# Softmax denominators kept per octet: double-buffering the group sums between the back stage and the octet normalisation of the attention pipeline

A Trainium2 kernel in raw Bass, reviewed for correctness before it was run.

## The reference

~~~python
import numpy as np
import jax
import jax.numpy as jnp
def _softmax(x, axis=-1):
    return jax.nn.softmax(x, axis=axis)
def _gelu(x):
    return jax.nn.gelu(x, approximate=True)
def _silu(x):
    return jax.nn.silu(x)
def _sigmoid(x):
    return jax.nn.sigmoid(x)
def _layernorm(x, axis=-1, eps=1e-05):
    m = jnp.mean(x, axis=axis, keepdims=True)
    v = jnp.var(x, axis=axis, keepdims=True)
    return (x - m) / jnp.sqrt(v + eps)
def _scatter_add(tgt, idx, src, axis=0):
    return tgt.at[idx].add(src)
def _segment_sum(src, seg, n):
    return jax.ops.segment_sum(src, seg, n)
kernel_name = 'mk_xattn_ffn_d1_seqx_r8_5beb38'
def setup_inputs(seed: int=0):
    np.random.seed(seed)
    _w = jnp.asarray
    def _rec_inputs():
        import jax
        import jax.numpy as jnp
        _rk = jax.random.key(seed)
        x = -0.0003929 + 0.9999 * jax.random.normal(jax.random.fold_in(_rk, 1), (4, 256, 512), jnp.float32)
        _lenS = 256 - jax.random.randint(jax.random.fold_in(_rk, 7), (4,), 0, max(1, 256 // 4) + 1, jnp.int32)
        _lenS2 = 64 - jax.random.randint(jax.random.fold_in(_rk, 8), (4,), 0, max(1, 64 // 4) + 1, jnp.int32)
        _ctx_1024P = jax.random.normal(jax.random.fold_in(_rk, 11), (4, 16, 128), jnp.float32)
        _ctx_1024c = jax.random.dirichlet(jax.random.fold_in(_rk, 511), 0.3 * jnp.ones((16,), jnp.float32), (4, 64))
        _ctx_1024t = jnp.einsum('bsk,bkd->bsd', _ctx_1024c, _ctx_1024P)
        _ctx_1024t = _ctx_1024t * jax.lax.rsqrt(jnp.mean(jnp.square(_ctx_1024t)) + 1e-12) * 0.953939
        ctx_1024 = -1.39393e-06 + 0.999914 * (_ctx_1024t + 0.3 * jax.random.normal(jax.random.fold_in(_rk, 611), (4, 64, 128), jnp.float32))
        _validS = jnp.arange(256)[None, :] < _lenS[:, None]
        _validS2 = jnp.arange(64)[None, :] < _lenS2[:, None]
        _causal = jnp.tril(jnp.ones((256, 256), dtype=bool))
        mask_SxS2_ff0 = jnp.where(jnp.ones((256, 64), dtype=bool), 0.0, -1000000000.0).astype(jnp.float32)
        return (x, ctx_1024, mask_SxS2_ff0)
    x, ctx_1024, mask_SxS2_ff0 = _rec_inputs()
    def _L0_xattn_setup():
        import math
        import jax, jax.numpy as jnp
        import numpy as np
        N_HEADS = 32
        N_KV_HEADS = 8
        N_REP = N_HEADS // N_KV_HEADS
        HEAD_DIM = 512 // N_HEADS
        key = jax.random.key(seed)
        kq, kk, kv = jax.random.split(key, 3)
        B, S, T = (2, 256, 256)
        q = jax.random.normal(kq, (B, S, N_HEADS * HEAD_DIM), dtype=jnp.float32)
        k = jax.random.normal(kk, (B, T, N_KV_HEADS * HEAD_DIM), dtype=jnp.float32)
        v = jax.random.normal(kv, (B, T, N_KV_HEADS * HEAD_DIM), dtype=jnp.float32)
        mask = jnp.zeros((S, T), dtype=jnp.float32)
        return {'q': q, 'k': k, 'v': v, 'start_pos': 0, 'mask': mask}
    _L0_xattn_all = _L0_xattn_setup()
    _L0_xattn_in = {k: v for k, v in _L0_xattn_all.items() if k in ()}
    del _L0_xattn_all
    def _L0_ffn_setup():
        import jax, jax.numpy as jnp
        import numpy as np
        BS = 128
        FP8_MAX = 448.0
        def act_quant(x):
            T, K = x.shape
            xb = x.reshape(T, K // BS, BS)
            amax = jnp.max(jnp.abs(xb), axis=-1)
            scale = amax / FP8_MAX + 1e-12
            xq = (xb / scale[:, :, None]).reshape(T, K)
            return (xq, scale)
        def linear_dsv3(x, wq, w_scale):
            T, K = x.shape
            N = wq.shape[0]
            xq, xs = act_quant(x)
            xdq = (xq.reshape(T, K // BS, BS) * xs[:, :, None]).reshape(T, K)
            wdq = (wq.reshape(N // BS, BS, K // BS, BS) * w_scale[:, None, :, None]).reshape(N, K)
            return xdq @ wdq.T
        key = jax.random.key(seed)
        ks = jax.random.split(key, 4)
        DIM, INTER = (512, 1792)
        def make_qweight(k, n, m):
            w = jax.random.normal(k, (n, m), dtype=jnp.float32) * 0.02
            wb = w.reshape(n // BS, BS, m // BS, BS)
            amax = jnp.max(jnp.abs(wb), axis=(1, 3))
            scale = amax / FP8_MAX + 1e-12
            wq = (wb / scale[:, None, :, None]).reshape(n, m)
            return (wq, scale)
        x = jax.random.normal(ks[0], (2, 128, DIM), dtype=jnp.float32)
        w1, w1_scale = make_qweight(ks[1], INTER, DIM)
        w3, w3_scale = make_qweight(ks[2], INTER, DIM)
        w2, w2_scale = make_qweight(ks[3], DIM, INTER)
        return {'x': x, 'w1': w1, 'w1_scale': w1_scale, 'w3': w3, 'w3_scale': w3_scale, 'w2': w2, 'w2_scale': w2_scale}
    _L0_ffn_all = _L0_ffn_setup()
    _L0_ffn_in = {k: v for k, v in _L0_ffn_all.items() if k in ('w1', 'w1_scale', 'w3', 'w3_scale', 'w2', 'w2_scale')}
    del _L0_ffn_all
    return {'x': x, 'ctx_1024': ctx_1024, 'mask_SxS2_ff0': mask_SxS2_ff0, 'L0_ffn_w1': _L0_ffn_in['w1'], 'L0_ffn_w1_scale': _L0_ffn_in['w1_scale'], 'L0_ffn_w3': _L0_ffn_in['w3'], 'L0_ffn_w3_scale': _L0_ffn_in['w3_scale'], 'L0_ffn_w2': _L0_ffn_in['w2'], 'L0_ffn_w2_scale': _L0_ffn_in['w2_scale']}
def reference(x, ctx_1024, mask_SxS2_ff0, L0_ffn_w1, L0_ffn_w1_scale, L0_ffn_w3, L0_ffn_w3_scale, L0_ffn_w2, L0_ffn_w2_scale):
    import jax
    import jax.numpy as jnp
    def _L0_xattn_ref(q, k, v, start_pos, mask):
        import math
        import jax, jax.numpy as jnp
        import numpy as np
        N_HEADS = 32
        N_KV_HEADS = 8
        N_REP = N_HEADS // N_KV_HEADS
        HEAD_DIM = 512 // N_HEADS
        b, s, _ = q.shape
        t = k.shape[1]
        xq = q.reshape(b, s, N_KV_HEADS, N_REP, HEAD_DIM)
        xk = k.reshape(b, t, N_KV_HEADS, HEAD_DIM)
        xv = v.reshape(b, t, N_KV_HEADS, HEAD_DIM)
        scores = jnp.einsum('bsgrd,btgd->bgrst', xq, xk) / math.sqrt(HEAD_DIM)
        scores = scores + mask
        probs = jax.nn.softmax(scores.astype(jnp.float32), axis=-1).astype(q.dtype)
        out = jnp.einsum('bgrst,btgd->bsgrd', probs, xv)
        return out.reshape(b, s, N_HEADS * HEAD_DIM)
    def _L0_ffn_ref(x, w1, w1_scale, w3, w3_scale, w2, w2_scale):
        import jax, jax.numpy as jnp
        import numpy as np
        BS = 128
        FP8_MAX = 448.0
        def act_quant(x):
            T, K = x.shape
            xb = x.reshape(T, K // BS, BS)
            amax = jnp.max(jnp.abs(xb), axis=-1)
            scale = amax / FP8_MAX + 1e-12
            xq = (xb / scale[:, :, None]).reshape(T, K)
            return (xq, scale)
        def linear_dsv3(x, wq, w_scale):
            T, K = x.shape
            N = wq.shape[0]
            xq, xs = act_quant(x)
            xdq = (xq.reshape(T, K // BS, BS) * xs[:, :, None]).reshape(T, K)
            wdq = (wq.reshape(N // BS, BS, K // BS, BS) * w_scale[:, None, :, None]).reshape(N, K)
            return xdq @ wdq.T
        B, S, D = x.shape
        xf = x.reshape(-1, D)
        g = linear_dsv3(xf, w1, w1_scale)
        u = linear_dsv3(xf, w3, w3_scale)
        h = jax.nn.silu(g) * u
        y = linear_dsv3(h, w2, w2_scale)
        return y.reshape(B, S, D)
    x = x + _L0_xattn_ref(_layernorm(x, axis=-1), ctx_1024, ctx_1024, 0, mask_SxS2_ff0)
    x = x + _L0_ffn_ref(_layernorm(x, axis=-1), L0_ffn_w1, L0_ffn_w1_scale, L0_ffn_w3, L0_ffn_w3_scale, L0_ffn_w2, L0_ffn_w2_scale)
    return x
_drawn_inputs = setup_inputs
def setup_inputs(seed=0):
    import zlib
    import numpy as np
    out = dict(_drawn_inputs(seed))
    spreads = {'mask_SxS2_ff0': (0.0, 0.649)}
    factors = {'L0_ffn_w1_scale': 8.0, 'L0_ffn_w3_scale': 8.0, 'L0_ffn_w2_scale': 8.0}
    for name, (base, spread) in spreads.items():
        noise = np.random.default_rng([zlib.crc32(name.encode()), seed]).standard_normal(out[name].shape)
        drawn = base * np.exp(spread * noise) if base else spread * noise
        out[name] = jnp.asarray(drawn.astype(out[name].dtype))
    for name, factor in factors.items():
        out[name] = (out[name] * factor).astype(out[name].dtype)
    return out
~~~

## The kernel before

This version failed with a data race:

~~~text
RaceCondition: Single-core race (core 0)
READ(sum8) without proper synchronization with prior op WRITE(sum8) which is DVE instruction #45, but this READ is only synchronized with DVE instructions through #44.
Prior Instruction I-1620 : DVE TensorTensor wait:S[dve_link]>=R[DVE_tmp_1617] out=[dt.float32@sum8_set:[[16, 128], [1, 8]]] in=[dt.float32@sum16_set:[[32, 128], [1, 8]], dt.float32@sum16_set+8:[[32, 128], [1, 8]]] op=AluOpType.add  update:S[e_summed]++1
Current Instruction I-1622 : DVE Reciprocal wait:S[e_summed]>=R[DVE_tmp_1555] out=[dt.float32@inv8_set:[[16, 128], [1, 16]]] in=[dt.float32@sum8_set:[[16, 128], [1, 16]]]  update:S[dve_link]++1
~~~

~~~python
from contextlib import ExitStack
import numpy as np
import concourse.bass as bass
from concourse import mybir
F32 = mybir.dt.float32
F32R = mybir.dt.float32r
I32 = mybir.dt.int32
ALU = mybir.AluOpType
ACT = mybir.ActivationFunctionType
AX = mybir.AxisListType
P = 128
B, S, T, D, INTER = 4, 256, 64, 512, 1792
OCTS = D // P
GROUPS = 8
HALVES = T // 32
TB = S // 32
BLOCK = 2 * S
CHUNKS = INTER // P
STEPS = CHUNKS // 2
SLOTS = 3 * STEPS
UNITS = 3 * CHUNKS
RING = 7
STAGE = 3
AHEAD = 3
SEEDS = 3
EPS = 1e-5
RSQRT_MAGIC = float(0x5F3759DF)
FRONT = [5 + 3 * g // 2 for g in range(GROUPS)]
def group_in(slot, shift):
    return FRONT.index(slot - shift) if slot - shift in FRONT else None
def build(nc, xq, xr, kd, vd, mask, sel, scales, w1, w3, w2, out):
    with ExitStack() as ctx:
        def sb(name, shape, dt=F32):
            return ctx.enter_context(nc.sbuf_tensor(name, shape, dt))
        def sem(name):
            return ctx.enter_context(nc.semaphore(name))
        x_q = sb("x_q", [P, OCTS, S])
        res = [sb(f"res{k}", [P, OCTS, BLOCK]) for k in range(2)]
        xn_hi = [sb(f"xn_hi{k}", [P, OCTS, BLOCK], F32R) for k in range(2)]
        xn_lo = [sb(f"xn_lo{k}", [P, OCTS, BLOCK], F32R) for k in range(2)]
        q_split = sb("q_split", [P, 2, OCTS, S], F32R)
        k_raw = sb("k_raw", [P, GROUPS * HALVES, P])
        v_raw = sb("v_raw", [P, GROUPS * HALVES, P])
        k_hi = sb("k_hi", [P, GROUPS * HALVES, P], F32R)
        k_lo = sb("k_lo", [P, GROUPS * HALVES, P], F32R)
        v_hi = sb("v_hi", [P, GROUPS * HALVES, P], F32R)
        v_lo = sb("v_lo", [P, GROUPS * HALVES, P], F32R)
        mask_raw = sb("mask_raw", [P, S])
        mask_split = sb("mask_split", [P, S], F32R)
        sel_raw = sb("sel_raw", [P, HALVES, P])
        sel_r = sb("sel_r", [P, HALVES, P], F32R)
        ones = sb("ones", [P, P])
        zeros = sb("zeros", [P, BLOCK], mybir.dt.bfloat16)
        fsum = sb("fsum", [P, 2, S])
        fsum1 = sb("fsum1", [P, S])
        xc = [sb(f"xc{k}", [P, OCTS, S]) for k in range(2)]
        xsq = sb("xsq", [P, OCTS, S])
        var8 = sb("var8", [P, TB])
        shifted = sb("shifted", [P, TB], I32)
        rs8 = sb("rs8", [P, TB])
        newton = sb("newton", [P, TB])
        rstd = sb("rstd", [P, S])
        max16 = sb("max16", [P, HALVES, TB])
        max8 = sb("max8", [P, TB])
        max_rows = sb("max_rows", [P, S])
        shifted_s = sb("shifted_s", [P, 2, HALVES, S])
        e = sb("e", [P, 2, HALVES, S])
        e_hi = sb("e_hi", [P, 2, HALVES, S], F32R)
        e_lo = sb("e_lo", [P, 2, HALVES, S], F32R)
        sum16 = sb("sum16", [P, 2, HALVES, TB])
        sum8 = sb("sum8", [P, 2, TB])
        inv8 = sb("inv8", [P, 2, TB])
        inv_rows = sb("inv_rows", [P, S])
        att = sb("att", [P, S])
        w_raw = sb("w_raw", [P, STAGE, 4, P])
        w_hi = sb("w_hi", [P, RING, 4, P], F32R)
        w_lo = sb("w_lo", [P, RING, 4, P], F32R)
        scl = sb("scl", [P, CHUNKS + 1, 3, 4])
        th = sb("th", [P, BLOCK])
        tg = sb("tg", [P, BLOCK])
        h = sb("h", [P, 2, BLOCK])
        h_hi = sb("h_hi", [P, 2, BLOCK], F32R)
        h_lo = sb("h_lo", [P, 2, BLOCK], F32R)
        bank = [ctx.enter_context(nc.psum_tensor(f"bank{k}", [P, BLOCK], F32)) for k in range(8)]
        y_ps, g_ps, u_ps = bank[0:4], bank[4], bank[5]
        mean_ps = bank[7][:, S:2 * S]
        s_banks = {True: [bank[6], g_ps], False: [bank[6], bank[6]]}
        a_banks = {True: [bank[7], u_ps], False: [bank[7], bank[7]]}
        in_const = sem("in_const")
        in_xq = sem("in_xq")
        in_xr = [sem(f"in_xr{k}") for k in range(2)]
        in_k = sem("in_k")
        in_v = sem("in_v")
        in_w = [sem(f"in_w{k}") for k in range(STAGE)]
        out_done = sem("out_done")
        const_set = sem("const_set")
        const_act = sem("const_act")
        mask_done = sem("mask_done")
        scl_done = sem("scl_done")
        dve_link = sem("dve_link")
        ln_sum = sem("ln_sum")
        ln_stat = sem("ln_stat")
        ln_xc = sem("ln_xc")
        ln_sq = sem("ln_sq")
        ln_xn = sem("ln_xn")
        q_hi_done = sem("q_hi_done")
        q_lo_done = sem("q_lo_done")
        k_hi_done = sem("k_hi_done")
        k_lo_done = sem("k_lo_done")
        v_hi_done = sem("v_hi_done")
        v_lo_done = sem("v_lo_done")
        s_done = sem("s_done")
        s_taken = sem("s_taken")
        e_done = sem("e_done")
        e_hi_done = sem("e_hi_done")
        e_lo_done = sem("e_lo_done")
        e_summed = sem("e_summed")
        pv_done = sem("pv_done")
        a_taken = sem("a_taken")
        res_done = sem("res_done")
        xn_hi_done = sem("xn_hi_done")
        xn_lo_done = sem("xn_lo_done")
        wd_done = sem("wd_done")
        w_hi_done = sem("w_hi_done")
        w_lo_done = sem("w_lo_done")
        g_done = sem("g_done")
        u_done = sem("u_done")
        y_step = sem("y_step")
        th_done = sem("th_done")
        tg_done = sem("tg_done")
        h_done = sem("h_done")
        h_hi_done = sem("h_hi_done")
        h_lo_done = sem("h_lo_done")
        y_taken = sem("y_taken")
        GU0, Y0 = 1, 2
        LINKS_LN = 1 + 1 + 4 + 3 * SEEDS + 1 + 1
        LINKS = 2 * LINKS_LN + GROUPS * 4 + OCTS * 2
        def chunk(blk, i, j):
            return CHUNKS * blk + STEPS * i + j
        def unit_ahead(blk, i, slot):
            u = UNITS * blk + SLOTS * i + slot + AHEAD
            return u, not (isinstance(u, int) and u >= 2 * UNITS)
        block = ctx.enter_context(nc.Block())
        @block.sync
        def _(sp):
            def load_query(b):
                if b > 0:
                    sp.wait_ge(ln_xc, 2 * b - 1)
                sp.dma_start(x_q[:, :, :], xq[b, :, :, :]).then_inc(in_xq, 16)
            def load_keys_values(b):
                if b > 0:
                    sp.wait_ge(k_lo_done, b)
                sp.dma_start(k_raw[:, :, :], kd[b, :, :, :]).then_inc(in_k, 16)
                if b > 0:
                    sp.wait_ge(v_lo_done, b)
                sp.dma_start(v_raw[:, :, :], vd[b, :, :, :]).then_inc(in_v, 16)
            def load_residual(b):
                sp.dma_start(res[b // 2][:, :, (b % 2) * S:(b % 2 + 1) * S], xr[b, :, :, :])\
                  .then_inc(in_xr[b // 2], 16)
            def load_unit(u):
                n, kind = u % UNITS // 3, u % 3
                if u >= STAGE:
                    sp.wait_ge(w_lo_done, u - STAGE + 1)
                sp.dma_start(w_raw[:, u % STAGE, :, :], [w1, w3, w2][kind][n, :, :, :])\
                  .then_inc(in_w[u % STAGE], 16)
            def store_block(blk):
                for o in range(OCTS):
                    sp.wait_ge(y_taken, OCTS * blk + o + 1)
                    sp.dma_start(out[blk, :, o, :], res[blk][:, o, :]).then_inc(out_done, 16)
            load_query(0)
            load_keys_values(0)
            sp.dma_start(mask_raw[:, :], mask).then_inc(in_const, 16)
            sp.dma_start(sel_raw[:, :, :], sel).then_inc(in_const, 16)
            sp.dma_start(scl[:, :, :, :], scales).then_inc(in_const, 16)
            load_residual(0)
            load_residual(1)
            for u in range(AHEAD):
                load_unit(u)
            load_query(1)
            load_keys_values(1)
            load_residual(2)
            load_residual(3)
            load_query(2)
            load_keys_values(2)
            for u in range(AHEAD, 2 * UNITS):
                load_unit(u)
                if u == SLOTS:
                    load_query(3)
                    load_keys_values(3)
                if u == UNITS + 2 * STAGE:
                    store_block(0)
            store_block(1)
            sp.wait_ge(out_done, 16 * 2 * OCTS)
        @block.tensor
        def _(pe):
            def stat(count):
                pe.wait_ge(ln_sum, count)
                pe.matmul(mean_ps, ones[:, :], fsum1[:, :], start=True, stop=True).then_inc(ln_stat, 1)
            def scores(b, g, two):
                n = GROUPS * b + g
                if g == 0:
                    pe.wait_ge(k_hi_done, b + 1)
                    pe.wait_ge(k_lo_done, b + 1)
                    pe.wait_ge(q_hi_done, b + 1)
                pe.wait_ge(q_lo_done, n + 1)
                if g >= (2 if two else 1):
                    pe.wait_ge(s_taken, n - (1 if two else 0))
                dst = s_banks[two][g % 2]
                q = q_split[:, g % 2, g // 2, :]
                for half in range(HALVES):
                    d, k = dst[:, half * S:(half + 1) * S], HALVES * g + half
                    pe.matmul(d, sel_r[:, half, :], mask_split[:, :], start=True, stop=False)
                    pe.matmul(d, k_hi[:, k, :], q, start=False, stop=False)
                    last = pe.matmul(d, k_lo[:, k, :], q, start=False, stop=True)
                last.then_inc(s_done, 1)
            def values(b, g, two):
                n, o = GROUPS * b + g, g // 2
                if g == 0:
                    pe.wait_ge(v_hi_done, b + 1)
                    pe.wait_ge(v_lo_done, b + 1)
                if g % 2 == 0 and o >= (2 if two else 1):
                    pe.wait_ge(a_taken, OCTS * b + o - (1 if two else 0))
                pe.wait_ge(e_hi_done, n + 1)
                pe.wait_ge(e_lo_done, n + 1)
                d = a_banks[two][o % 2][:, 0:S]
                for half in range(HALVES):
                    k = HALVES * g + half
                    hi, lo = e_hi[:, g % 2, half, :], e_lo[:, g % 2, half, :]
                    pe.matmul(d, v_hi[:, k, :], hi, start=(g % 2 == 0 and half == 0), stop=False)
                    pe.matmul(d, v_hi[:, k, :], lo, start=False, stop=False)
                    last = pe.matmul(d, v_lo[:, k, :], hi, start=False, stop=(g % 2 == 1 and half == HALVES - 1))
                last.then_inc(pv_done, 1)
            def attention(b, slot, two):
                if slot == 0:
                    stat(4 * b + 1)
                if slot == 2:
                    stat(4 * b + 2)
                g = group_in(slot, -1)
                if g is not None:
                    scores(b, g, two)
                g = group_in(slot, 2)
                if g is not None:
                    values(b, g, two)
                if slot == 18:
                    stat(4 * b + 3)
                if slot == 20:
                    stat(4 * b + 4)
            def hidden_half(blk, i, j, kind):
                n, ring = chunk(blk, i, j), (3 * j + kind) % RING
                pe.wait_ge(w_hi_done, 3 * n + kind + 1)
                pe.wait_ge(w_lo_done, 3 * n + kind + 1)
                if j > 0:
                    pe.wait_ge([tg_done, h_done][kind], n)
                dst = [g_ps, u_ps][kind]
                for o in range(OCTS):
                    hi, lo = xn_hi[blk][:, o, :], xn_lo[blk][:, o, :]
                    pe.matmul(dst[:, :], w_hi[:, ring, o, :], hi, start=(o == 0), stop=False)
                    pe.matmul(dst[:, :], w_hi[:, ring, o, :], lo, start=False, stop=False)
                    last = pe.matmul(dst[:, :], w_lo[:, ring, o, :], hi, start=False, stop=(o == OCTS - 1))
                last.then_inc([g_done, u_done][kind], 1)
            def output_step(blk, i, j):
                n, ring = chunk(blk, i, j), (3 * j + 2) % RING
                pe.wait_ge(w_hi_done, 3 * n + 3)
                pe.wait_ge(w_lo_done, 3 * n + 3)
                pe.wait_ge(h_hi_done, n + 1)
                pe.wait_ge(h_lo_done, n + 1)
                hi, lo = h_hi[:, j % 2, :], h_lo[:, j % 2, :]
                for o in range(OCTS):
                    y = y_ps[o][:, :]
                    pe.matmul(y, w_hi[:, ring, o, :], hi, start=False, stop=False, skip_group_check=True)
                    pe.matmul(y, w_hi[:, ring, o, :], lo, start=False, stop=False, skip_group_check=True)
                    last = pe.matmul(y, w_lo[:, ring, o, :], hi, start=False, stop=False, skip_group_check=True)
                last.then_inc(y_step, 1)
            def seed(blk):
                for o in range(OCTS):
                    z = pe.matmul(y_ps[o][:, :], zeros[:, 0:P], zeros[:, :], start=True, stop=True,
                                  skip_group_check=True)
                    if blk == 0:
                        z.then_inc([y_step, y_step, g_done, u_done][o], 1)
            def ffn(blk, i, attend):
                for j in range(STEPS):
                    hidden_half(blk, i, j, 0)
                    if attend:
                        attention(2 + i, 3 * j, False)
                    hidden_half(blk, i, j, 1)
                    if attend:
                        attention(2 + i, 3 * j + 1, False)
                    if j > 0:
                        output_step(blk, i, j - 1)
                    if attend:
                        attention(2 + i, 3 * j + 2, False)
                output_step(blk, i, STEPS - 1)
            pe.wait_ge(const_set, 2)
            pe.wait_ge(const_act, 2)
            pe.wait_ge(mask_done, 1)
            with pe.Fori(0, 2) as b:
                for slot in range(SLOTS):
                    attention(b, slot, True)
            pe.wait_ge(xn_hi_done, 2)
            pe.wait_ge(xn_lo_done, 2)
            seed(0)
            with pe.Fori(0, 2) as i:
                ffn(0, i, True)
            pe.wait_ge(xn_hi_done, 4)
            pe.wait_ge(xn_lo_done, 4)
            pe.wait_ge(y_taken, OCTS)
            seed(1)
            with pe.Fori(0, 2) as i:
                ffn(1, i, False)
        @block.vector
        def _(dve):
            def attention(b, slot, k, off, two):
                n_links = [LINKS * b + links_before(slot)]
                stream = res[k][:, :, bass.ds(off, S)]
                def link(ins):
                    n_links[0] = n_links[0] + 1
                    ins.then_inc(dve_link, 1)
                    dve.wait_ge(dve_link, n_links[0])
                def octet_sums(src):
                    link(dve.tensor_tensor(fsum[:, :, :], src[:, 0:2, :], src[:, 2:4, :], ALU.add))
                    dve.tensor_tensor(fsum1[:, :], fsum[:, 0, :], fsum[:, 1, :], ALU.add).then_inc(ln_sum, 1)
                def centre(src, which):
                    dve.wait_ge(ln_stat, 4 * b + 2 * which + 1)
                    dve.tensor_tensor(xc[which][:, :, :], src, mean_ps.unsqueeze(1).broadcast_to([P, OCTS, S]),
                                      ALU.subtract).then_inc(ln_xc, 1)
                def normalise(which, scale):
                    dve.wait_ge(ln_stat, 4 * b + 2 * which + 2)
                    link(dve.tensor_reduce(var8[:, :], mean_ps.rearrange("p (a b) -> p a b", b=32), AX.X, ALU.max,
                                           apply_transpose=True))
                    link(dve.tensor_scalar(var8[:, :], var8[:, :], EPS, None, ALU.add))
                    link(dve.tensor_scalar(shifted[:, :], var8[:, :].bitcast(I32), 1, None, ALU.logical_shift_right))
                    link(dve.tensor_scalar(rs8[:, :].bitcast(I32), shifted[:, :], -1.0, RSQRT_MAGIC,
                                           ALU.mult, ALU.add))
                    for _ in range(SEEDS):
                        link(dve.scalar_tensor_tensor(out=newton[:, :], in0=rs8[:, :], scalar=-0.5, in1=rs8[:, :],
                                                      op0=ALU.mult, op1=ALU.mult))
                        link(dve.tensor_tensor(newton[:, :], newton[:, :], var8[:, :], ALU.mult))
                        link(dve.scalar_tensor_tensor(out=rs8[:, :], in0=newton[:, :], scalar=1.5, in1=rs8[:, :],
                                                      op0=ALU.add, op1=ALU.mult))
                    link(dve.tensor_scalar(rs8[:, :], rs8[:, :], scale, None, ALU.mult))
                    link(dve.transpose(rstd[:, :].rearrange("p (a b) -> p a b", b=32),
                                       rs8[:, :].unsqueeze(2).broadcast_to([P, TB, 32])))
                    dve.tensor_tensor(xc[which][:, :, :], xc[which][:, :, :],
                                      rstd[:, :].unsqueeze(1).broadcast_to([P, OCTS, S]), ALU.mult).then_inc(ln_xn, 1)
                def front(g):
                    s = s_banks[two][g % 2][:, :]
                    dve.wait_ge(s_done, GROUPS * b + g + 1)
                    link(dve.tensor_reduce(max16[:, :, :].rearrange("p h j -> p (h j)"),
                                           s.rearrange("p (a b) -> p a b", b=32), AX.X, ALU.max,
                                           apply_transpose=True))
                    link(dve.tensor_tensor(max8[:, :], max16[:, 0, :], max16[:, 1, :], ALU.max))
                    link(dve.transpose(max_rows[:, :].rearrange("p (a b) -> p a b", b=32),
                                       max8[:, :].unsqueeze(2).broadcast_to([P, TB, 32])))
                    dve.tensor_tensor(shifted_s[:, g % 2, :, :], s.rearrange("p (h s) -> p h s", h=HALVES),
                                      max_rows[:, :].unsqueeze(1).broadcast_to([P, HALVES, S]),
                                      ALU.subtract).then_inc(s_taken, 1)
                def back(g):
                    dve.wait_ge(e_done, GROUPS * b + g + 1)
                    link(dve.tensor_reduce(sum16[:, g % 2, :, :].rearrange("p h j -> p (h j)"),
                                           e[:, g % 2, :, :].rearrange("p h (a b) -> p (h a) b", b=32), AX.X, ALU.add,
                                           apply_transpose=True))
                    dve.tensor_tensor(sum8[:, g % 2, :], sum16[:, g % 2, 0, :], sum16[:, g % 2, 1, :], ALU.add).then_inc(e_summed, 1)
                def octet(o):
                    dve.wait_ge(e_summed, GROUPS * b + 2 * o + 2)
                    link(dve.reciprocal(inv8[:, :, :].rearrange("p g j -> p (g j)"),
                                        sum8[:, :, :].rearrange("p g j -> p (g j)")))
                    link(dve.transpose(inv_rows[:, :].rearrange("p (a g b) -> p a g b", g=2, b=16),
                                       inv8[:, :, :].rearrange("p g j -> p j g").unsqueeze(3)
                                       .broadcast_to([P, TB, 2, 16])))
                    dve.wait_ge(pv_done, GROUPS * b + 2 * o + 2)
                    dve.tensor_tensor(att[:, :], a_banks[two][o % 2][:, 0:S], inv_rows[:, :],
                                      ALU.mult).then_inc(a_taken, 1)
                    dve.wait_ge(a_taken, OCTS * b + o + 1)
                    dve.tensor_tensor(res[k][:, o, bass.ds(off, S)], res[k][:, o, bass.ds(off, S)], att[:, :],
                                      ALU.add).then_inc(res_done, 1)
                if slot == 0:
                    dve.wait_ge(in_xq, 16 * b + 16)
                    octet_sums(x_q[:, :, :])
                if slot == 1:
                    centre(x_q[:, :, :], 0)
                if slot == 2:
                    dve.wait_ge(ln_sq, 2 * b + 1)
                    octet_sums(xsq[:, :, :])
                if slot == 3:
                    normalise(0, 0.25)
                g = group_in(slot, 0)
                if g is not None:
                    front(g)
                g = group_in(slot, 1)
                if g is not None:
                    back(g)
                g = group_in(slot, 3)
                if g is not None and g % 2 == 1:
                    octet(g // 2)
                if slot == 18:
                    dve.wait_ge(res_done, OCTS * b + OCTS)
                    octet_sums(stream)
                if slot == 19:
                    centre(stream, 1)
                    dve.wait_ge(ln_sq, 2 * b + 2)
                    octet_sums(xsq[:, :, :])
                if slot == 20:
                    normalise(1, 1.0)
            def links_before(slot):
                n = 0
                for s in range(slot):
                    n += {0: 1, 2: 1, 3: LINKS_LN - 2, 18: 1, 19: 1, 20: LINKS_LN - 2}.get(s, 0)
                    n += 3 * (group_in(s, 0) is not None) + (group_in(s, 1) is not None)
                    n += 2 * ((group_in(s, 3) or 0) % 2)
                return n
            def dequantise(blk, i, slot):
                u, there = unit_ahead(blk, i, slot)
                if not there:
                    return
                n, kind = (STEPS * i + (slot + AHEAD) // 3), slot % 3
                if isinstance(n, int):
                    n = n % CHUNKS if n > CHUNKS else n
                w = w_raw[:, slot % STAGE, :, :]
                dve.wait_ge(in_w[slot % STAGE], 16 * (UNITS // STAGE * blk + SLOTS // STAGE * i
                                                      + (slot + AHEAD) // STAGE + 1))
                dve.tensor_tensor(w, w, scl[:, bass.ds(n, 1), kind, :].rearrange("p a o -> p (a o)")
                                  .unsqueeze(2).broadcast_to([P, 4, P]), ALU.mult).then_inc(wd_done, 1)
            def gate(n):
                dve.wait_ge(th_done, n + 1)
                dve.scalar_tensor_tensor(out=tg[:, :], in0=th[:, :], scalar=1.0, in1=g_ps[:, :],
                                         op0=ALU.add, op1=ALU.mult).then_inc(tg_done, 1)
            def hidden(n, j):
                dve.wait_ge(u_done, n + 1 + GU0)
                dve.wait_ge(tg_done, n + 1)
                dve.tensor_tensor(h[:, j % 2, :], tg[:, :], u_ps[:, :], ALU.mult).then_inc(h_done, 1)
            def ffn(blk, i, attend):
                for j in range(STEPS):
                    n = chunk(blk, i, j)
                    for third in range(3):
                        slot = 3 * j + third
                        dequantise(blk, i, slot)
                        if third == 0:
                            gate(n)
                        if third == 1:
                            hidden(n, j)
                        if attend:
                            attention(2 + i, slot, 1, S * i, False)
            def output(blk):
                dve.wait_ge(y_step, CHUNKS * (blk + 1) + Y0)
                for o in range(OCTS):
                    dve.tensor_tensor(res[blk][:, o, :], y_ps[o][:, :], res[blk][:, o, :],
                                      ALU.add).then_inc(y_taken, 1)
            dve.wait_ge(in_const, 48)
            dve.wait_ge(const_act, 2)
            dve.tensor_tensor(mask_split[T:P, :], mask_raw[T:P, :], mask_split[T:P, :],
                              ALU.subtract).then_inc(mask_done, 1)
            dve.tensor_scalar(scl[:, :, 2, :], scl[:, :, 2, :], 0.5, None, ALU.mult).then_inc(scl_done, 1)
            dve.wait_ge(in_xr[0], 32)
            with dve.Fori(0, 2) as b:
                for slot in range(SLOTS):
                    attention(b, slot, 0, S * b, True)
            dve.wait_ge(scl_done, 1)
            for u in range(AHEAD):
                dequantise(0, -1, SLOTS - AHEAD + u)
            dve.wait_ge(in_xr[1], 32)
            with dve.Fori(0, 2) as i:
                ffn(0, i, True)
            output(0)
            for i in range(2):
                ffn(1, i, False)
            output(1)
        @block.scalar
        def _(act):
            def attention(b, slot, k, off):
                if slot == 0:
                    act.wait_ge(in_k, 16 * b + 16)
                    act.activation(k_hi[:, :, :], k_raw[:, :, :], ACT.Copy).then_inc(k_hi_done, 1)
                if slot == 1:
                    act.wait_ge(ln_xc, 2 * b + 1)
                    act.activation(xsq[:, :, :], xc[0][:, :, :], ACT.Square).then_inc(ln_sq, 1)
                    act.wait_ge(in_v, 16 * b + 16)
                    act.activation(v_hi[:, :, :], v_raw[:, :, :], ACT.Copy).then_inc(v_hi_done, 1)
                if slot == 3:
                    act.wait_ge(ln_xn, 2 * b + 1)
                    act.activation(q_split[0:64, 0, :, :], xc[0][0:64, :, :], ACT.Copy)
                    act.activation(q_split[64:P, 1, :, :], xc[0][64:P, :, :], ACT.Copy).then_inc(q_hi_done, 1)
                g = group_in(slot, 0)
                if g is not None:
                    n = GROUPS * b + g
                    act.wait_ge(s_taken, n + 1)
                    if g >= 2:
                        act.wait_ge(e_lo_done, n - 1)
                    act.activation(e[:, g % 2, :, :], shifted_s[:, g % 2, :, :], ACT.Exp).then_inc(e_done, 1)
                    act.wait_ge(e_done, n + 1)
                    if g >= 2:
                        act.wait_ge(pv_done, n - 1)
                    act.activation(e_hi[:, g % 2, :, :], e[:, g % 2, :, :], ACT.Copy).then_inc(e_hi_done, 1)
                if slot == 19:
                    act.wait_ge(ln_xc, 2 * b + 2)
                    act.activation(xsq[:, :, :], xc[1][:, :, :], ACT.Square).then_inc(ln_sq, 1)
                if slot == 20:
                    act.wait_ge(ln_xn, 2 * b + 2)
                    act.activation(xn_hi[k][:, :, bass.ds(off, S)], xc[1][:, :, :], ACT.Copy).then_inc(xn_hi_done, 1)
            def split_unit(blk, i, slot):
                u, there = unit_ahead(blk, i, slot)
                if not there:
                    return
                n, kind = chunk(blk, i, 0) + (slot + AHEAD - RING) // 3, (slot + AHEAD - RING) % 3
                if not isinstance(i, int) or blk > 0:
                    act.wait_ge([g_done, u_done, y_step][kind], n + 1 + [GU0, GU0, Y0][kind])
                act.wait_ge(wd_done, u + 1)
                act.activation(w_hi[:, (slot + AHEAD) % RING, :, :], w_raw[:, slot % STAGE, :, :],
                               ACT.Copy).then_inc(w_hi_done, 1)
            def ffn(blk, i, attend):
                for j in range(STEPS):
                    n = chunk(blk, i, j)
                    for third in range(3):
                        slot = 3 * j + third
                        if third == 0:
                            act.wait_ge(g_done, n + 1 + GU0)
                            act.activation(th[:, :], g_ps[:, :], ACT.Tanh, scale=0.5).then_inc(th_done, 1)
                        if third == 2:
                            act.wait_ge(h_done, n + 1)
                            act.activation(h_hi[:, j % 2, :], h[:, j % 2, :], ACT.Copy).then_inc(h_hi_done, 1)
                        split_unit(blk, i, slot)
                        if attend:
                            attention(2 + i, slot, 1, S * i)
            act.wait_ge(in_const, 48)
            act.activation(sel_r[:, :, :], sel_raw[:, :, :], ACT.Copy).then_inc(const_act, 1)
            act.activation(mask_split[:, :], mask_raw[:, :], ACT.Copy).then_inc(const_act, 1)
            with act.Fori(0, 2) as b:
                for slot in range(SLOTS):
                    attention(b, slot, 0, S * b)
            for u in range(AHEAD):
                split_unit(0, -1, SLOTS - AHEAD + u)
            with act.Fori(0, 2) as i:
                ffn(0, i, True)
            for i in range(2):
                ffn(1, i, False)
        @block.gpsimd
        def _(pool):
            def low(dst, whole, high):
                return pool.tensor_tensor(dst, whole, high.bitcast(F32), ALU.subtract)
            def attention(b, slot, k, off):
                if slot == 0:
                    pool.wait_ge(k_hi_done, b + 1)
                    low(k_lo[:, :, :], k_raw[:, :, :], k_hi[:, :, :]).then_inc(k_lo_done, 1)
                if slot == 3:
                    pool.wait_ge(k_lo_done, b + 1)
                    pool.wait_ge(q_hi_done, b + 1)
                    for g in range(GROUPS):
                        if g > 0:
                            pool.wait_ge(q_lo_done, GROUPS * b + g)
                        own = slice(64 * (g % 2), 64 * (g % 2) + 64)
                        other = slice(64 - 64 * (g % 2), P - 64 * (g % 2))
                        low(q_split[other, g % 2, g // 2, :], xc[0][own, g // 2, :],
                            q_split[own, g % 2, g // 2, :]).then_inc(q_lo_done, 1)
                if slot == 4:
                    pool.wait_ge(q_lo_done, GROUPS * b + GROUPS)
                    pool.wait_ge(v_hi_done, b + 1)
                    low(v_lo[:, :, :], v_raw[:, :, :], v_hi[:, :, :]).then_inc(v_lo_done, 1)
                g = group_in(slot, 0)
                if g is not None:
                    pool.wait_ge(e_hi_done, GROUPS * b + g + 1)
                    low(e_lo[:, g % 2, :, :], e[:, g % 2, :, :], e_hi[:, g % 2, :, :]).then_inc(e_lo_done, 1)
                if slot == 20:
                    pool.wait_ge(xn_hi_done, b + 1)
                    low(xn_lo[k][:, :, bass.ds(off, S)], xc[1][:, :, :],
                        xn_hi[k][:, :, bass.ds(off, S)]).then_inc(xn_lo_done, 1)
            def split_unit(blk, i, slot):
                u, there = unit_ahead(blk, i, slot)
                if not there:
                    return
                pool.wait_ge(w_hi_done, u + 1)
                low(w_lo[:, (slot + AHEAD) % RING, :, :], w_raw[:, slot % STAGE, :, :],
                    w_hi[:, (slot + AHEAD) % RING, :, :]).then_inc(w_lo_done, 1)
            def ffn(blk, i, attend):
                for j in range(STEPS):
                    n = chunk(blk, i, j)
                    for third in range(3):
                        slot = 3 * j + third
                        if third == 2:
                            pool.wait_ge(h_hi_done, n + 1)
                            low(h_lo[:, j % 2, :], h[:, j % 2, :], h_hi[:, j % 2, :]).then_inc(h_lo_done, 1)
                        split_unit(blk, i, slot)
                        if attend:
                            attention(2 + i, slot, 1, S * i)
            pool.memset(ones[:, :], 1.0 / D).then_inc(const_set, 1)
            pool.memset(zeros[:, :], 0.0).then_inc(const_set, 1)
            with pool.Fori(0, 2) as b:
                for slot in range(SLOTS):
                    attention(b, slot, 0, S * b)
            for u in range(AHEAD):
                split_unit(0, -1, SLOTS - AHEAD + u)
            with pool.Fori(0, 2) as i:
                ffn(0, i, True)
            for i in range(2):
                ffn(1, i, False)
def kernel(x, ctx_1024, mask_SxS2_ff0, L0_ffn_w1, L0_ffn_w1_scale, L0_ffn_w3, L0_ffn_w3_scale,
           L0_ffn_w2, L0_ffn_w2_scale):
    import concourse.bacc as bacc
    from concourse.bass_utils import run_bass_kernel_spmd
    x6 = np.asarray(x).reshape(B, S, OCTS, 2, 4, 16)
    c = np.asarray(ctx_1024).reshape(B, HALVES, 32, GROUPS, 16)
    kd = np.zeros((B, 2, 4, 16, GROUPS, HALVES, 4, 32), np.float32)
    vd = np.zeros((B, 4, 32, GROUPS // 2, 2, HALVES, 4, 2, 16), np.float32)
    ck = c.transpose(0, 4, 3, 1, 2)
    cv = c.transpose(0, 2, 3, 1, 4).reshape(B, 32, GROUPS // 2, 2, HALVES, 16)
    for r in range(4):
        for two in range(2):
            kd[:, two, r, :, :, :, r, :] = ck
            vd[:, r, :, :, two, :, r, two, :] = cv[:, :, :, two]
    mask_t = np.asarray(mask_SxS2_ff0).T
    sel = np.zeros((2, T, HALVES, 4, 32), np.float32)
    for t in range(T):
        sel[:, t, t // 32, :, t % 32] = 1.0
    def up_weights(w):
        w = np.asarray(w).reshape(CHUNKS, P, OCTS, 2, 4, 16)
        return w.transpose(0, 4, 3, 5, 2, 1).reshape(CHUNKS, P, OCTS, P)
    w2 = np.asarray(L0_ffn_w2).reshape(OCTS, 2, 4, 16, CHUNKS, P).transpose(4, 5, 0, 2, 1, 3)
    scales = np.stack([np.asarray(L0_ffn_w1_scale), np.asarray(L0_ffn_w3_scale),
                       np.asarray(L0_ffn_w2_scale).T], axis=1)
    scales = np.concatenate([scales, scales[:1]], axis=0)
    arrays = {
        "xq": x6.transpose(0, 3, 4, 5, 2, 1).reshape(B, P, OCTS, S),
        "xr": x6.transpose(0, 4, 3, 5, 2, 1).reshape(B, P, OCTS, S),
        "kd": kd.reshape(B, P, GROUPS * HALVES, P),
        "vd": vd.reshape(B, P, GROUPS * HALVES, P),
        "mask": np.concatenate([mask_t, mask_t], axis=0),
        "sel": sel.reshape(P, HALVES, P),
        "scales": np.broadcast_to(scales, (P,) + scales.shape),
        "w1": up_weights(L0_ffn_w1),
        "w3": up_weights(L0_ffn_w3),
        "w2": w2.reshape(CHUNKS, P, OCTS, P),
    }
    arrays = {name: np.ascontiguousarray(a) for name, a in arrays.items()}
    nc = bacc.Bacc("TRN2", target_bir_lowering=False, num_devices=1)
    args = {name: nc.dram_tensor(f"{name}_dram", a.shape, F32, kind="ExternalInput").ap()
            for name, a in arrays.items()}
    args["out"] = nc.dram_tensor("out_dram", (2, P, OCTS, BLOCK), F32, kind="ExternalOutput").ap()
    build(nc, **args)
    r = run_bass_kernel_spmd(nc, [{f"{name}_dram": a for name, a in arrays.items()}], core_ids=[0])
    got = r.results[0]["out_dram"].reshape(2, 4, 2, 16, OCTS, 2, S)
    return np.ascontiguousarray(got.transpose(0, 5, 6, 4, 2, 1, 3).reshape(B, S, D))
~~~

## The change

The attention pipeline on the vector engine runs softmax sums for one octet while an earlier octet still waits to be normalised. The change gives `sum8` a second copy, chosen by octet parity, so that `back(g)` for the next octet writes beside the pair that `octet(o)` is about to invert. `octet(o)` then reads the two groups of its own octet as one contiguous run of sixteen values. The rest of the schedule, in which attention for the second half of the batch is interleaved with the feed-forward of the first, stays as it was.

~~~diff
--- before.py
+++ after.py
@@ -67,9 +67,9 @@
         e = sb("e", [P, 2, HALVES, S])
         e_hi = sb("e_hi", [P, 2, HALVES, S], F32R)
         e_lo = sb("e_lo", [P, 2, HALVES, S], F32R)
         sum16 = sb("sum16", [P, 2, HALVES, TB])
-        sum8 = sb("sum8", [P, 2, TB])
+        sum8 = sb("sum8", [P, 2, 2, TB])
         inv8 = sb("inv8", [P, 2, TB])
         inv_rows = sb("inv_rows", [P, S])
         att = sb("att", [P, S])
         w_raw = sb("w_raw", [P, STAGE, 4, P])
@@ -358,13 +358,13 @@
                     dve.wait_ge(e_done, GROUPS * b + g + 1)
                     link(dve.tensor_reduce(sum16[:, g % 2, :, :].rearrange("p h j -> p (h j)"),
                                            e[:, g % 2, :, :].rearrange("p h (a b) -> p (h a) b", b=32), AX.X, ALU.add,
                                            apply_transpose=True))
-                    dve.tensor_tensor(sum8[:, g % 2, :], sum16[:, g % 2, 0, :], sum16[:, g % 2, 1, :], ALU.add).then_inc(e_summed, 1)
+                    dve.tensor_tensor(sum8[:, g // 2 % 2, g % 2, :], sum16[:, g % 2, 0, :], sum16[:, g % 2, 1, :], ALU.add).then_inc(e_summed, 1)
                 def octet(o):
                     dve.wait_ge(e_summed, GROUPS * b + 2 * o + 2)
                     link(dve.reciprocal(inv8[:, :, :].rearrange("p g j -> p (g j)"),
-                                        sum8[:, :, :].rearrange("p g j -> p (g j)")))
+                                        sum8[:, o % 2, :, :].rearrange("p g j -> p (g j)")))
                     link(dve.transpose(inv_rows[:, :].rearrange("p (a g b) -> p a g b", g=2, b=16),
                                        inv8[:, :, :].rearrange("p g j -> p j g").unsqueeze(3)
                                        .broadcast_to([P, TB, 2, 16])))
                     dve.wait_ge(pv_done, GROUPS * b + 2 * o + 2)
~~~

## The check

The check is the build for the chip, then a run in the instruction-level simulator with its race detector on. The run must end, and the outputs must be finite and agree with the reference within bounds. The ways it can end:

A. it passes
B. a data race: two accesses to the same memory (SBUF, PSUM or DRAM) that nothing orders, a PSUM bank conflict among them
C. a semaphore race: a wait that different increments can meet, or an increment or clear that is not ordered with a wait and can change what the wait sees
D. deadlock or hang: instructions wait on each other for ever, whether the build finds the cycle, the simulator stops, or the run times out
E. NaN or inf turns up in an output or on the way
F. wrong values: finite, but they differ from the reference by more than the check allows
G. a read of memory that was never written or still holds another tile's data, or an access out of bounds
H. the build refuses the kernel: no space, an operand or instruction that the hardware rules do not allow, or a check of the builder such as low-precision accumulation
I. the chip stops the program with an error

## The review, before the run

**The changed buffer.** `FRONT` is [5,6,8,9,11,12,14,15]. On the vector engine `back(g)` runs at slots 6,7,9,10,12,13,15,16 and `octet` at 9,12,15,18. Within a slot `back` comes before `octet`.
- Slot 9: `back(2)` writes `sum8[:,1,0]`, `octet(0)` reads `sum8[:,0]`. Its wait, e_summed ≥ 8b+2, covers `back(0)` and `back(1)`.
- Slot 12: `back(4)` writes [0,0], `octet(1)` reads [1] after count 4.
- Slot 15: `back(6)` writes [1,0], `octet(2)` reads [0] after count 6.
- Slot 18: `octet(3)` reads [1] after count 8.

The old overlap, a write at offset 0 against a read of 0..15, is gone. Reuse of a half is safe because the earlier reciprocal is a `link`, so it has completed. Two copies suffice, since `back` is at most one octet ahead. The extra 64 bytes bring SBUF to about 200 KiB per partition, which fits.

**Rest of octet.** `inv8` and `inv_rows` are linked. `att` is read after `a_taken`, and `res_done` is awaited before the slot-18 sums. The 4-D `transpose` gives partition r·32+two·16+d, which matches `xr` and `vd`.

**Link counts.** A layer norm has 17 links, so a batch has 34+32+8 = 74 = `LINKS`. `links_before` agrees slot by slot.

**Attention reuse.**
- `e[g%2]`: `back(g-2)` sits two slots before `front(g)`, so `s_taken` covers the vector read and `e_lo_done` ≥ n-1 covers the pool read.
- `e_hi` waits for `pv_done` ≥ n-1. `shifted_s` is protected by the `e_done` wait of `back(g-2)`.
- Bank 6 and bank 4 (`two`): `s_taken` ≥ n-1. With one bank the wait is ≥ n.
- Bank 7 and bank 5: `a_taken` ≥ 4b+o-1, or 4b+o with one bank.
- `mean_ps` shares bank 7, but `stat` falls at slots 0, 2, 18 and 20, and values at 7 to 17. `ln_sum` at slot 18 comes after `octet(3)`, so clearing the written bits of the bank cuts no open accumulation.
- The next batch's `k_hi`, `v_hi`, `q_split` and `xc` are ordered through `ln_xn`, `ln_xc` and `s_done`.

**Feed-forward.**
- The seed matmuls add 2 to `y_step` and 1 each to `g_done` and `u_done`, matching `Y0` and `GU0`. For i=0 the slots 0..3 wait for 1, 1, 1, 2, all met by the seed.
- Ring: unit u replaces u-7. 21 is a multiple of 7 and of 3, so indices hold over trips. `in_w` waits 16·(u//3+1).
- `STEPS` is odd, so chunks 6 and 7 use the same half of `h`. `output_step(6)` waits on `h_hi_done` and `h_lo_done` before chunk 7's hidden matmuls, so this is ordered.
- `tg` is rewritten by `gate(n)` with no direct wait on `hidden(n-1)`. ScalarE waited for `h_done` ≥ n before the tanh that supplies `th_done`, which orders it.
- j=0 has no `tg_done` or `h_done` wait; the preceding `output_step` supplies that order.
- `y_ps` is zeroed with start=True, so later start=False matmuls add to zero, as the Trainium skill's page "PSUM — Partial Sum Buffer" requires. `seed(1)` waits for `y_taken` ≥ 4.

**Deadlock.** Walking slots 0 to 20 with one bank, `scores(4)` needs `front(3)` at slot 9, and `values(2)` at slot 10 needs `octet(0)` at slot 9, which needs `values(1)` at slot 8. No cycle appears. The sync queue's `store_block(0)` follows unit 48, which needs only unit 45, split after `output(0)`.

**Numerics.** Three-term float32r splits, max-shifted softmax, three Newton steps, and the 0.5 of silu folded into the w2 scales are sound. Scale row 14 repeats row 0 for the next block.

**Least trusted.** The parts the earlier run never reached deserve the least trust: the 4-D broadcast transpose in `octet` and the interleaved feed-forward phase, where several orders hold only transitively.

Chances: A 0.78, B 0.08, C 0.02, D 0.04, E 0.01, F 0.05, G 0.01, H 0.01, I 0.00.

Forecast: A.

## The result

The version failed with a data race.

~~~text
RaceCondition: Serialization hazard (Pool instruction with Q7 core 4 writing SBUF partitions 64-79 then Pool instruction with Q7 core 0 writing SBUF partitions 64-79): the earlier instruction is Pool instruction #55 and engine Pool is only synchronized with Pool instructions through #51 when the current instruction issues; two Q7 cores both reading, or both writing, the same 16 SBUF partitions at the same time can corrupt data and hang the Pool engine (seen on trn2 hardware). Make the Pool engine wait for the earlier instruction's completion before it issues the current one.
Earlier instruction:
I-3365 :  PL TensorTensor wait:S[w_hi_done]>=R[Pool_tmp_3362] out=[dt.float32r@w_lo_set+3072:[[3584, 128], [1, 512]]] in=[dt.float32@w_raw_set:[[1536, 128], [1, 512]], dt.float32@w_hi_set+3072:[[3584, 128], [1, 512]]] op=AluOpType.subtract  update:S[w_lo_done]++1
Current instruction:
I-3368 :  PL TensorTensor wait:S[q_hi_done]>=R[Pool_tmp_3344] out=[dt.float32r@q_split_set+131072:[[2048, 64], [1, 256]]] in=[dt.float32@xc0_set:[[1024, 64], [1, 256]], dt.float32@q_split_set:[[2048, 64], [1, 256]]] op=AluOpType.subtract  update:S[q_lo_done]++1
~~~

## The repair

A later version passed the same check. Against the failing version:

~~~diff
--- before.py
+++ after.py
@@ -536,12 +536,12 @@
         def _(pool):
             def low(dst, whole, high):
                 return pool.tensor_tensor(dst, whole, high.bitcast(F32), ALU.subtract)
-            def attention(b, slot, k, off):
+            def attention(b, slot, k, off, own_last):
                 if slot == 0:
                     pool.wait_ge(k_hi_done, b + 1)
                     low(k_lo[:, :, :], k_raw[:, :, :], k_hi[:, :, :]).then_inc(k_lo_done, 1)
                 if slot == 3:
-                    pool.wait_ge(k_lo_done, b + 1)
+                    pool.wait_ge(*own_last)
                     pool.wait_ge(q_hi_done, b + 1)
                     for g in range(GROUPS):
                         if g > 0:
@@ -550,8 +550,8 @@
                         other = slice(64 - 64 * (g % 2), P - 64 * (g % 2))
                         low(q_split[other, g % 2, g // 2, :], xc[0][own, g // 2, :],
                             q_split[own, g % 2, g // 2, :]).then_inc(q_lo_done, 1)
+                    pool.wait_ge(q_lo_done, GROUPS * b + GROUPS)
                 if slot == 4:
-                    pool.wait_ge(q_lo_done, GROUPS * b + GROUPS)
                     pool.wait_ge(v_hi_done, b + 1)
                     low(v_lo[:, :, :], v_raw[:, :, :], v_hi[:, :, :]).then_inc(v_lo_done, 1)
                 g = group_in(slot, 0)
@@ -579,12 +579,12 @@
                             low(h_lo[:, j % 2, :], h[:, j % 2, :], h_hi[:, j % 2, :]).then_inc(h_lo_done, 1)
                         split_unit(blk, i, slot)
                         if attend:
-                            attention(2 + i, slot, 1, S * i)
+                            attention(2 + i, slot, 1, S * i, (w_lo_done, unit_ahead(blk, i, slot)[0] + 1))
             pool.memset(ones[:, :], 1.0 / D).then_inc(const_set, 1)
             pool.memset(zeros[:, :], 0.0).then_inc(const_set, 1)
             with pool.Fori(0, 2) as b:
                 for slot in range(SLOTS):
-                    attention(b, slot, 0, S * b)
+                    attention(b, slot, 0, S * b, (k_lo_done, b + 1))
             for u in range(AHEAD):
                 split_unit(0, -1, SLOTS - AHEAD + u)
             with pool.Fori(0, 2) as i:
~~~

## Which parts matter

Each of these was run through the same check:

- only the part of the repair at lines 553 to 554 (from `if slot == 4:`) of the failing version: failed with a data race, as before
- the repair without its part at lines 544 to 544 (from `pool.wait_ge(k_lo_done, b + 1)`) of the failing version: failed with a data race, as before
- the repair without its part at lines 553 to 554 (from `if slot == 4:`) of the failing version: failed with a data race ("RaceCondition: Serialization hazard (Pool instruction with Q7 core 0 reading SBUF partitions 64-79 then Pool instruction with Q7 core 4 reading SBUF partitions 64-79): the earlier instruction is Pool instruction #63 and engine Pool is only synchronized with Pool instructions through #62 when the current instruction issues; two Q7 cores both reading, or both writing, the same 16 SBUF partitions at the same time can corrupt data and hang the Pool engine (seen on trn2 hardware). Make the Pool engine wait for the earlier instruction's completion before it is")

## Why

**The fault.** It lies on the Pool engine and has nothing to do with `sum8`. Most Pool instructions here cover 128 partitions, with input and output on the same ones. The eight instructions of slot 3 shift partitions. For g=0, `own` is 0–63 and `other` is 64–127, so they read partitions 0–63 and write 64–127. The tool shows Q7 core 0 writing partitions 64–79, which core 4 writes in a 128-partition instruction. Here one writes `w_lo` and the other `q_split`.

Inside the group, each instruction after the first waits on `q_lo_done`. At the edges of the group, two waits of Pool on its own semaphores give that separation. Before the eight stands `pool.wait_ge(k_lo_done, b + 1)`. After them, at slot 4, stands `pool.wait_ge(q_lo_done, GROUPS * b + GROUPS)`.

**Where they hold.** In the first phase only `attention` runs. Pool has no instruction at slots 1 and 2, so the `k_lo` subtraction is directly in front of the first shifting one. Slot 4 follows at once.

**Where they stop holding.** In `ffn` each slot calls `split_unit` before `attention`. After the split of slot 0 the order is:
- `k_lo`;
- the split of slot 1;
- `h_lo` and the split of slot 2;
- the split of slot 3;
- the shifting instruction for g=0.

The wait for `k_lo_done` now reaches only four instructions back from the latest one. That is the tool's gap, through #51 against #55. The offset `w_lo_set+3072` is 6·512, ring place 6, and (3+3) % 7 = 6 identifies the split of slot 3. `q_split_set+131072` is 64·2048, partition 64, so the current instruction is g=0.

A plain count from the start puts this split 49th in trip i=0 and 96th in trip i=1. The tool's #55 is below 96, so it is trip i=0. The difference of six in numbering is not explained by anything shown.

**The second site.** If #55 is the split, the eight instructions are #56 to #63. In `ffn` the split of slot 4 runs before the `q_lo_done` wait inside `attention` at slot 4. Pool then knows only #62, from the wait in front of g=7. The run without the part at lines 553–554 reports exactly #63 against #62. Core 0 reads 64–79, the `own` of g=7, and then core 4 reads the same partitions.

**The repair.** `pool.wait_ge(*own_last)` waits in `ffn` for `w_lo_done` at `unit_ahead(blk, i, slot)[0] + 1`. At slot 3 that is 21i+7. Three prelude units and slots 0 to 3 make 7 increments by then at i=0, so it is the latest Pool instruction. The new parameter and the two call sites only carry this wait. The first phase still gets `(k_lo_done, b + 1)`.

Moving the `q_lo_done` wait to the end of slot 3 puts it before the split of slot 4. The runs of parts show both sides are needed: without the first the check fails as before, and without the second it fails at the second site. These are real completion waits, so they cure the overlap.

The `sum8` change is untouched by the repair, and the repaired version passes, so it did remove the earlier vector race. The Pool order was already in the version before it, whose check stopped on that race.

## On a chip

Probably harmful: the tool's message says two Q7 cores writing, or both reading, the same 16 partitions at the same time can corrupt data and hang the Pool engine, and that this was seen on trn2 hardware. The Trainium skill's page "GPSIMD Engine Reference" supports the overlap in time, since it says a core starts the next Pool instruction while other cores may still be writing the previous one. This kernel was not run on a chip.

## The review in hindsight

The review forecast A and gave B 0.08. What went wrong is an omission. The nearest line, "The next batch's `k_hi`, `v_hi`, `q_split` and `xc` are ordered through `ln_xn`, `ln_xc` and `s_done`", orders buffers, and nothing shown contradicts it. No line of the review asks whether consecutive Pool instructions on different buffers must be kept apart.

The code gave the clue. `pool.wait_ge(k_lo_done, b + 1)` at slot 3 is Pool waiting on its own work, yet `k_lo` is not an operand of the instructions that follow. What the wait does directly is separate Pool instructions. The slices `own` and `other` show why: input and output lie in different halves of the partitions.

Asking whether that wait still names the last Pool instruction in `ffn` would have shown `split_unit` and `h_lo` in between. The same question at slot 4 shows the split ahead of the `q_lo_done` wait.

The review did place little trust in "the interleaved feed-forward phase", which is where the fault is, but for orders that "hold only transitively", which is not the cause. Its reading of `sum8` held.

## What to carry to other kernels

When a stage is reused inside another loop, list one engine's instructions in order again, because a wait on its own semaphore may no longer name the latest one. A self-wait with no data behind it may be a sign of such a rule, and both the entry and the exit of the guarded group need checking. A race report ends the check, so curing it says nothing of later phases.
